# Two transformer layers: feed-forward, attention, low-rank attention and block-quantised feed-forward

A Trainium2 kernel in raw Bass, and a series of changes to it. Each change is traced through the code, then its result is given.

The activations stay in the SBUF tensor `x` while each engine's `program` runs the phases in one fixed order: feed-forward, projection, attention, a second feed-forward, a block-quantised feed-forward, then projection, attention and block-quantised feed-forward again, with semaphores as the only order between engines. In `ffn_phase`, ScalarE makes hidden slices 0 to `HA - 1` and VectorE makes slices `HA` to `HP - 1` in `h_sb`; VectorE also folds slices `HP` to 15 into `hsum` through the two `hv` buffers. The PE accumulates these slices into `bank[2 + par]` with diagonal weights `dw2`, and `hsum` with `ident`, while `par` alternates the buffers from unit to unit. In attention, SP stacks bf16 parts of q and k into `qst` and `kst`, VectorE takes row maxima, and the PE transposes them into `bank[3]` for ScalarE to copy into `nmT`. Weight quantisation steps for the later phase are interleaved into the passes of `dve_hidden`.

## The inputs

The reference program's inputs, by name, type and shape:

~~~text
L0_attn_x: float32 [8, 256, 128]
L0_attn_ocr_context: float32 [4, 256, 128]
L0_attn_Wq: float32 [128, 128]
L0_attn_bq: float32 [128]
L0_attn_Wk: float32 [128, 128]
L0_attn_bk: float32 [128]
L0_attn_Wv: float32 [128, 128]
L0_attn_bv: float32 [128]
L0_attn_Wo: float32 [128, 128]
L0_attn_bo: float32 [128]
L0_attn_ocr_bias: float32 [128]
L0_ffn_Win: float32 [128, 64]
L0_ffn_bin_: float32 [64]
L0_ffn_W1: float32 [64, 16]
L0_ffn_b1: float32 [64, 16]
L0_ffn_W2: float32 [64, 16]
L0_ffn_b2: float32 [64]
L0_ffn_Wout: float32 [64, 128]
L0_ffn_bout: float32 [128]
L1_attn_W_dq: float32 [64, 128]
L1_attn_W_uq: float32 [128, 64]
L1_attn_W_dkv: float32 [64, 128]
L1_attn_W_uk: float32 [128, 64]
L1_attn_W_uv: float32 [128, 64]
L1_attn_W_o: float32 [128, 128]
L1_ffn_w_gate: float32 [352, 128]
L1_ffn_w_up: float32 [352, 128]
L1_ffn_w_down: float32 [128, 352]
~~~

## The kernel

This version passes the check below. Parts that the changes do not touch are left out, as marked.

~~~python
import numpy as np
import concourse.bass as bass
from concourse import mybir
from contextlib import ExitStack
B, S, D = 8, 256, 128
P = 128
H, HD = 16, 8
NT = B * S // P
M, INNER = 64, 16
KVL, QL = 64, 64
FI = 352
BLK = 16
NPART = 3
NQK = NPART * NPART * HD
NST = NQK + NPART
EPS = 1e-5
BAND = 2
BAND_UNIT = 10.0
QSCALE = BAND_UNIT / HD ** 0.5
HH = H // 2
HA = 9
HP = 11
NEG = -1e30
ROUND = 1.5 * 2.0 ** 22
EXP_BITS = 0x7F800000
TIE_DOWN = 1.0 - 2.0 ** -22
PACKED = [("bin2", 1), ("w1", INNER), ("b1", INNER), ("w2", INNER), ("b2", 1), ("win", M), ("wout", D), ("bout", D),
          ("wqT", D), ("wkT", D), ("wvT", D), ("woT", D), ("bq", 1), ("ocr", 1), ("bk", 1), ("bv", D), ("bo", D),
          ("wuk", KVL), ("wuv", KVL), ("lwoT", D), ("wdn", FI)]
PACKED64 = [("wdq", D), ("wuqT", D), ("wdkv", D)]
PK_FFN = sum(w for _, w in PACKED[:8])
def build(nc, A, out_d):
    f32, bf16, i32 = mybir.dt.float32, mybir.dt.bfloat16, mybir.dt.int32
    ALU, ACT, AX = mybir.AluOpType, mybir.ActivationFunctionType, mybir.AxisListType
    ctx = ExitStack()
    sems = {}
    def sem(name):
        if name not in sems:
            sems[name] = ctx.enter_context(nc.semaphore(name))
        return sems[name]
    with ctx:
        def sb(name, shape, dt=f32):
            return ctx.enter_context(nc.sbuf_tensor(name, shape, dt))
        psum = ctx.enter_context(nc.psum_tensor("psum", [P, 8, 512], f32))
        bank = [psum[:, i] for i in range(8)]
        x = sb("x", [P, NT, D])
        ident = sb("ident", [P, P])
        identb = sb("identb", [P, P], bf16)
        bandm = sb("bandm", [P, P + BAND], bf16)
        bandm2 = sb("bandm2", [P, P + BAND], bf16)
        maskqk = sb("maskqk", [P, P], bf16)
        maskkq = sb("maskkq", [P, P], bf16)
        mhalf = sb("mhalf", [P, 4])
        band_f = sb("band_f", [P, P + 2 * BAND])
        mask_f = sb("mask_f", [P, P])
        mask_f2 = sb("mask_f2", [P, P])
        pk = sb("pk", [P, sum(w for _, w in PACKED)])
        pk64 = sb("pk64", [QL, sum(w for _, w in PACKED64)])
        def packed(tensor, layout, name):
            lo = sum(w for _, w in layout[:[k for k, _ in layout].index(name)])
            return tensor[:, lo:lo + dict(layout)[name]]
# ... lines 62 to 65 left out
        b2e = sb("b2e", [P, 1])
        dw2 = sb("dw2", [P, HP, P])
        hbout = sb("hbout", [P, D])
        wqT, wkT, wvT, woT, bq, ocr, bk, bv, bo = (packed(pk, PACKED, k) for k in ("wqT", "wkT", "wvT", "woT", "bq", "ocr", "bk", "bv", "bo"))
# ... lines 70 to 83 left out
        def two(name, shape, dt=f32):
            return [sb(f"{name}{i}", shape, dt) for i in range(2)]
# ... lines 86 to 100 left out
        q_dram = nc.dram_tensor("q_dram", (2, B, NPART, NPART, HD, H, S), bf16).ap()
        k_dram = nc.dram_tensor("k_dram", (2, B, NPART, HD, H, S), bf16).ap()
        v_all = sb("v_all", [P, NT, H, HD])
        v_b = two("v_b", [P, 2, H, 32])
        qst = [sb(f"qst{i}", [NST, HH, S], bf16) for i in range(4)]
        kst = [sb(f"kst{i}", [NST, HH, S], bf16) for i in range(4)]
        nm3 = two("nm3", [P, HH, 3])
        nm = two("nm", [P, HH, 2])
# ... lines 109 to 117 left out
        def quant_buffers(tag, width):
            return {k: sb(f"{tag}_{k}", [P, width]) for k in "vptq"} | \
                   {k: sb(f"{tag}_{k}", [P, width // BLK]) for k in ("am", "sc0", "sc1", "rr", "rs")}
# ... lines 121 to 129 left out
        def wait(eng, name, value):
            if isinstance(value, int) and value <= 0:
                return
            eng.wait_ge(sem(name), value)
        def step(eng, which, ph, k):
            for name, v in ph["entry"].get((which, k), []):
                eng.wait_ge(sem(name), v)
            if which in ph:
                ph[which](eng, k + ph["first"], k % 2, lambda lag: 0 <= k - lag < ph["n"])
        def loop(eng, which, ph, lo, hi):
            if which in ph:
                with eng.Fori(lo // 2, hi // 2) as i:
                    ph[which](eng, 2 * i + ph["first"], 0, lambda lag: True)
                    ph[which](eng, 2 * i + (ph["first"] + 1), 1, lambda lag: True)
        def tiles(lo, n):
            return x[:, bass.ds(lo, n)]
        def ln_stats(dve, nu, par, lo, nt, ready):
            wait(dve, *ready)
            wait(dve, "ln_xn", nu)
            for t in range(nt):
                last = nc.vector.bn_stats(stat[par][:, t], x[:, bass.ds(lo + t, 1)].rearrange("p a d -> p (a d)"))
            last.then_inc(sem("ln_stat"), 1)
            dve.wait_ge(sem("ln_stat"), nu + 1)
            nc.vector.memset(carrier[:], 0.0)
            for t in range(nt):
                last = nc.vector.bn_aggr(mv[par][:, t], stat[par][:, t])
            last.then_inc(sem("ln_mv"), 1)
            dve.wait_ge(sem("ln_mv"), nu + 1)
            nc.vector.tensor_scalar(veps[par][:, 0:nt], mv[par][:, 0:nt, 1], EPS, None, ALU.add).then_inc(sem("ln_veps"), 1)
        def ln_norm(dve, nu, par, lo, nt, readers):
            dve.wait_ge(sem("ln_rstd"), nu + 1)
            for name, v in readers:
                wait(dve, name, v)
            for t in range(nt):
                last = nc.vector.tensor_scalar(xn[par][:, t], x[:, bass.ds(lo + t, 1)].rearrange("p a d -> p (a d)"),
                                               mv[par][:, t, 0:1], rstd[par][:, t:t + 1], ALU.subtract, ALU.mult)
            last.then_inc(sem("ln_xn"), 1)
        def ln_pool(pool, nu, par, nt):
            pool.wait_ge(sem("ln_veps"), nu + 1)
            nc.gpsimd.tensor_tensor(rstd[par][:, 0:nt], veps[par][:, 0:nt], mhalf[:, 0:nt], ALU.pow).then_inc(sem("ln_rstd"), 1)
        def xT_pe(pe, nu, tu, par):
            pe.wait_ge(sem("ln_xn"), nu + 1)
            wait(pe, "xT_copied", tu)
            for t in range(4):
                last = nc.tensor.transpose(bank[0][:, t * P:(t + 1) * P], xn[par][:, t], ident[:])
            last.then_inc(sem("xT_ps"), 1)
        def xT_act(act, tu, par, reader, count):
            act.wait_ge(sem("xT_ps"), tu + 1)
            wait(act, reader, count)
            nc.scalar.activation(xT[par][:], bank[0], ACT.Copy).then_inc(sem("xT_copied"), 1)
        def bias_pool(pool, lo, nt, bias, ready, value, done):
            pool.wait_ge(sem(ready), value)
            nc.gpsimd.tensor_tensor(tiles(lo, nt), tiles(lo, nt), bias[:].unsqueeze(1).to_broadcast([P, nt, D]), ALU.add).then_inc(sem(done), 1)
        SPLIT_AT = 3
        def ffn_phase(inst, nu0, tu0, x_ready, entry, quantise={}):
            f0 = 4 * inst
            def pe_s(pe, u, par):
                pe.wait_ge(sem("xT_copied"), u + (tu0 - f0) + 1)
                wait(pe, "f_s", u)
                nc.tensor.matmul(bank[1][0:M, 0:256], win[:], xT[par][:, 0:256], start=True, stop=True)
                nc.tensor.matmul(bank[1][M:P, 0:256], win[:], xT[par][:, 256:512], start=True, stop=True).then_inc(sem("f_sps"), 1)
            def pe_g(pe, u, par, js):
                if js[0] == 0:
                    wait(pe, "f_g", u - 1)
                for j in js:
                    if j < HA:
                        pe.wait_ge(sem("f_ha"), u * HA + (j + 1))
                    elif j < HP:
                        pe.wait_ge(sem("f_hd"), u * (HP - HA) + (j - HA + 1))
                    else:
                        pe.wait_ge(sem("f_sum"), (u + 1) * (INNER - HP))
                    last = nc.tensor.matmul(bank[2 + par][:, 0:256], dw2[:, j] if j < HP else ident[:],
                                            h_sb[par][:, j] if j < HP else hsum[par][:], start=(j == 0), stop=(j == HP))
                if js[-1] == HP:
                    last.then_inc(sem("f_gps"), 1)
            def pe_out(pe, u, par):
                pe.wait_ge(sem("f_g"), u + 1)
                wait(pe, "f_x", u - 1)
                for t in range(4):
                    r = slice(M * (t // 2), M * (t // 2) + M)
                    last = nc.tensor.matmul(bank[4 + 2 * par + t // 2][:, (t % 2) * P:(t % 2) * P + P], g_sb[par][r, (t % 2) * P:(t % 2) * P + P],
                                            wout[r, :], start=True, stop=True)
                last.then_inc(sem("f_ops"), 1)
            def pe_body(pe, k, par, there):
                if there(0):
                    xT_pe(pe, k + (nu0 - f0), k + (tu0 - f0), par)
                if there(2):
                    pe_out(pe, k - 2, par)
                if there(1):
                    pe_g(pe, k - 1, 1 - par, range(0, SPLIT_AT))
                if there(0):
                    pe_s(pe, k, par)
                if there(1):
                    pe_g(pe, k - 1, 1 - par, range(SPLIT_AT, HP + 1))
            def act_body(act, k, par, there):
                if there(0):
                    u = k
                    xT_act(act, u + (tu0 - f0), par, "f_sps", u - 1)
                    act.wait_ge(sem("f_sps"), u + 1)
                    wait(act, "f_gps", u - 1)
                    wait(act, "f_hv", (u - 1) * (INNER - HP))
                    nc.scalar.activation(s_sb[par][:], bank[1][:, 0:256], ACT.Identity, bias=bin2[:, 0:1]).then_inc(sem("f_s"), 1)
                    act.wait_ge(sem("f_s"), u + 1)
                    for j in range(HA):
                        nc.scalar.activation(h_sb[par][:, j], s_sb[par][:], ACT.Relu, bias=b1[:, j:j + 1], scale=w1[:, j:j + 1]).then_inc(sem("f_ha"), 1)
                if there(1):
                    u = k - 1
                    act.wait_ge(sem("f_gps"), u + 1)
                    wait(act, "f_ops", u - 1)
                    nc.scalar.activation(g_sb[1 - par][:], bank[3 - par][:, 0:256], ACT.Copy).then_inc(sem("f_g"), 1)
            def dve_hidden(dve, u, par):
                ns = INNER - HP
                dve.wait_ge(sem("f_s"), u + 1)
                wait(dve, "f_gps", u - 1)
                def hidden(out, j):
                    return nc.vector.tensor_scalar(out, s_sb[par][:], w1[:, j:j + 1], nb1[:, j:j + 1], ALU.mult, ALU.max)
                for i in range(ns):
                    j = HP + i
                    wait(dve, "f_sum", u * ns + max(i - 1, 0))
                    hidden(hv[i % 2][:], j).then_inc(sem("f_hv"), 1)
                    if i < HP - HA:
                        hidden(h_sb[par][:, HA + i], HA + i).then_inc(sem("f_hd"), 1)
                    if u in quantise:
                        for n in range(2 * i, min(2 * i + 2, STEPS)):
                            weight_step(dve, quantise[u], n)
                    dve.wait_ge(sem("f_hv"), u * ns + (i + 1))
                    if i == 0:
                        ins = nc.vector.tensor_scalar(hsum[par][:], hv[i % 2][:], w2[:, j:j + 1], b2e[:, 0:1], ALU.mult, ALU.add)
                    else:
                        dve.wait_ge(sem("f_sum"), u * ns + i)
                        ins = nc.vector.scalar_tensor_tensor(hsum[par][:], hv[i % 2][:], w2[:, j:j + 1], hsum[par][:], ALU.mult, ALU.add)
                    ins.then_inc(sem("f_sum"), 1)
            def dve_body(dve, k, par, there):
                if there(0):
                    nu = k + (nu0 - f0)
                    ln_stats(dve, nu, par, 4 * (k - f0), 4, x_ready(k - f0))
                if there(0):
                    ln_norm(dve, nu, par, 4 * (k - f0), 4, [("xT_ps", k + (tu0 - f0) - 1)])
                if there(1):
                    dve_hidden(dve, k - 1, 1 - par)
                if there(2):
                    u = k - 2
                    dve.wait_ge(sem("f_ops"), u + 1)
                    dve.wait_ge(sem("f_xb"), u + 1)
                    xs = tiles(4 * (u - f0), 4).rearrange("p (a t) d -> p a (t d)", a=2)
                    nc.vector.scalar_tensor_tensor(xs, psum[:, 4 + 2 * par:6 + 2 * par, 0:2 * P], 0.5, xs, ALU.mult, ALU.add).then_inc(sem("f_x"), 1)
            def pool_body(pool, k, par, there):
                if there(0):
                    ln_pool(pool, k + (nu0 - f0), par, 4)
                if there(1) and k - 1 in quantise:
                    weight_pool(pool, quantise[k - 1])
                if there(0):
                    bias_pool(pool, 4 * (k - f0), 4, hbout, "ln_xn", k + (nu0 - f0) + 1, "f_xb")
            return dict(pe=pe_body, act=act_body, dve=dve_body, pool=pool_body, first=f0, n=4, entry=entry)
        NSAVE = 16 * 2 * (NPART + 1)
# ... lines 285 to 297 left out
            def saved(eng, u):
                wait(eng, f"p_dram{u % 2}", NSAVE * (u // 2 + 1))
# ... lines 300 to 313 left out
            def act_second(act, u, par, which, tag):
                act.wait_ge(sem(f"p_{tag}r"), u + 1)
                nc.scalar.activation(parts[which][par][:, :, 1], qk_r[which][:], ACT.Copy).then_inc(sem(f"p_{tag}2"), 1)
            def split_first(eng, ops, u, par, which, tag):
                eng.wait_ge(sem(f"p_{tag}f"), u + 1)
                wait(eng, f"p_{tag}parts", u)
                ops.tensor_tensor(qk_r[which][:], qk_f[which][par][:], parts[which][par][:, :, 0], ALU.subtract).then_inc(sem(f"p_{tag}r"), 1)
            def split_second(eng, ops, u, par, which, tag):
                eng.wait_ge(sem(f"p_{tag}2"), u + 1)
                ops.tensor_tensor(parts[which][par][:, :, 2], qk_r[which][:], parts[which][par][:, :, 1], ALU.subtract).then_inc(sem(f"p_{tag}parts"), 1)
# ... lines 324 to 348 left out
            def act_body(act, k, par, there):
                if there(1):
                    act_first(act, k - 1, 1 - par, 0, "q")
                    act_first(act, k - 1, 1 - par, 1, "k")
                if there(0):
                    xT_act(act, k + (tu0 - p0), par, "p_vps", k - 1)
                for n in prepare.get(k - p0, []):
                    act_prepared(act, n)
                if there(1):
                    act_second(act, k - 1, 1 - par, 0, "q")
                    act_second(act, k - 1, 1 - par, 1, "k")
# ... lines 360 to 378 left out
            def sp_body(sp, k, par, there):
                if there(2):
                    sp_save(sp, k - 2, par)
            return dict(pe=pe_body, act=act_body, dve=dve_body, pool=pool_body, sp=sp_body, first=p0, n=4, entry=entry)
        PR = HH // 2
        NSTACK = 16 * (1 + NPART)
        NROW = 16 * NPART
        def attn_phase(inst):
            l0 = inst == 0
            q0 = 4 * inst
            b0 = 8 * inst
            def heads(slot):
                return HH * (slot % 2)
            def sp_stack(sp, qd, slot):
                bpar = slot // 2
                el = bass.ds(2 * (qd - q0) + bpar, 1)
                wait(sp, "a_pv", PR * 4 * qd + PR * (slot - 3))
                hs = slice(heads(slot), heads(slot) + HH)
                sp.dma_start(qst[slot][0:NQK], q_dram[inst, el, :, :, :, hs].rearrange("a i j d h t -> (a i j d) h t")).then_inc(sem(f"a_stack{slot}"), 16)
                for i in range(NPART):
                    r = slice(i * NPART * HD, (i + 1) * NPART * HD)
                    sp.dma_start(kst[slot][r], k_dram[inst, el, :, :, hs].rearrange("a j d h t -> (a j d) h t")).then_inc(sem(f"a_stack{slot}"), 16)
            def pool_vb(pool, qd, bpar):
                wait(pool, "a_pv", PR * 4 * qd + PR * (2 * bpar - 2))
                nc.gpsimd.tensor_copy(v_b[bpar][:, :, :, 0:HD], v_all[:, bass.ds(4 * (qd - q0) + 2 * bpar, 2)]).then_inc(sem("a_vb"), 1)
            def sp_rows(sp, qd, slot):
                sp.wait_ge(sem("a_nTc"), 4 * qd + (slot + 1))
                for i in range(NPART):
                    sp.dma_start(qst[slot][NQK + i:NQK + i + 1].rearrange("o h (t q) -> o h t q", q=P),
                                 nmT[slot % 2][32 * i:32 * i + 2 * HH, :]).then_inc(sem(f"a_row{slot}"), 16)
            def pe_scores(pe, qd, slot, p):
                if p == 0:
                    pe.wait_ge(sem(f"a_stack{slot}"), NSTACK * (qd + 1))
                for e in range(2):
                    h = 2 * p + e
                    wait(pe, "a_max", HH * 4 * qd + (HH * slot + h - 1))
                    ps = bank[e]
                    q, k = qst[slot][0:NQK, h], kst[slot][0:NQK, h]
                    if l0:
                        nc.tensor.matmul(ps[:, 0:S], q[:, 0:P], k[:, 0:S], start=True, stop=True)
# ... lines 419 to 426 left out
            def pe_shifted(pe, qd, slot, p):
# ... lines 428 to 430 left out
                for e in range(2):
                    h = 2 * p + e
                    ps = bank[4 + 2 * (p % 2) + e]
                    q, k = qst[slot][:, h], kst[slot][:, h]
                    if l0:
                        nc.tensor.matmul(ps[:, 0:P + BAND], k[:, 0:P], q[:, 0:P + BAND], start=True, stop=False)
# ... lines 437 to 464 left out
            def pe_ouT(pe, qd, slot):
# ... lines 466 to 472 left out
                last.then_inc(sem("a_ouT"), 1)
            def pe_maxT(pe, qd, slot):
                pe.wait_ge(sem("a_nmp"), 4 * qd + (slot + 1))
                wait(pe, "a_nTc", 4 * qd + slot)
                wait(pe, "a_o", 4 * qd + (slot - 2))
                if l0 and slot % 2 == 0:
                    wait(pe, "a_y", 2 * qd + (slot // 2) - 1)
                nc.tensor.transpose(bank[3][0:NPART * 32, 0:P], nmp[slot % 2][:].rearrange("p i r -> p (i r)"), ident[:]).then_inc(sem("a_nT"), 1)
# ... lines 481 to 496 left out
            def act_maxT(act, qd, slot):
                act.wait_ge(sem("a_nT"), 4 * qd + (slot + 1))
                wait(act, f"a_row{(slot - 2) % 4}", NROW * (qd + (1 if slot >= 2 else 0)))
                nc.scalar.activation(nmT[slot % 2][:], bank[3][0:NPART * 32, 0:P], ACT.Copy).then_inc(sem("a_nTc"), 1)
            def act_ou(act, qd, slot):
                act.wait_ge(sem("a_pv"), PR * 4 * qd + PR * (slot + 1))
                wait(act, "a_ouT", 4 * qd + (slot - 1))
                nc.scalar.activation(ou[slot % 2][:].rearrange("p g t q -> p (g t q)"), bank[2], ACT.Copy).then_inc(sem("a_ou"), 1)
            def act_oT(act, qd, bpar):
                act.wait_ge(sem("a_oT"), 2 * qd + (bpar + 1))
                wait(act, "a_yps", 2 * qd + bpar)
                nc.scalar.activation(oT[:].rearrange("d t q -> d (t q)"), bank[3][:, 0:2 * P], ACT.Copy).then_inc(sem("a_oTc"), 1)
            def dve_max(dve, qd, slot, p):
                for e in range(2):
                    h = 2 * p + e
                    dve.wait_ge(sem("a_s"), HH * 4 * qd + (HH * slot + h + 1))
                    if l0:
                        nc.vector.tensor_reduce(nm[slot % 2][:, h], bank[e].rearrange("p (t k) -> p t k", t=2), AX.X, ALU.max,
                                                negate=True).then_inc(sem("a_max"), 1)
                    else:
                        nc.vector.tensor_reduce(nm3[slot % 2][:, h], bank[e][:, 0:3 * P].rearrange("p (t k) -> p t k", t=3), AX.X, ALU.max,
                                                negate=True).then_inc(sem("a_max"), 1)
            def dve_split(dve, qd, slot):
                u = 4 * qd + slot
                dve.wait_ge(sem("a_max"), HH * 4 * qd + HH * (slot + 1))
                if not l0:
                    nc.vector.tensor_copy(nm[slot % 2][:, :, 0], nm3[slot % 2][:, :, 0])
                    nc.vector.tensor_tensor(nm[slot % 2][:, :, 1], nm3[slot % 2][:, :, 1], nm3[slot % 2][:, :, 2], ALU.min).then_inc(sem("a_nm"), 1)
                    dve.wait_ge(sem("a_nm"), u - (4 * q0 - 1))
                m = nm[slot % 2][:].rearrange("p h t -> p (h t)")
                nc.vector.tensor_copy(nmb[:, 0], m).then_inc(sem("a_n1"), 1)
                dve.wait_ge(sem("a_n1"), u + 1)
                nc.vector.tensor_tensor(nmr[:], m, nmb[:, 0], ALU.subtract).then_inc(sem("a_n2"), 1)
                dve.wait_ge(sem("a_n2"), u + 1)
                nc.vector.tensor_copy(nmb[:, 1], nmr[:]).then_inc(sem("a_n3"), 1)
                dve.wait_ge(sem("a_n3"), u + 1)
                nc.vector.tensor_tensor(nmb[:, 2], nmr[:], nmb[:, 1], ALU.subtract).then_inc(sem("a_n4"), 1)
                dve.wait_ge(sem("a_n4"), u + 1)
                wait(dve, "a_nT", u - 1)
                nc.vector.tensor_copy(nmp[slot % 2][:, :, 0:2 * HH], nmb[:]).then_inc(sem("a_nmp"), 1)
            def dve_norm(dve, qd, slot):
# ... lines 538 to 543 left out
                if slot % 2 == 0:
                    if l0:
                        wait(dve, "a_oT", 2 * qd + slot // 2 - 1)
                    else:
                        wait(dve, "a_x", 2 * (qd - q0) + slot // 2 - 1)
                nc.vector.tensor_tensor(o_sb[slot // 2][:, :, heads(slot):heads(slot) + HH], ps[:, :, :, 0:HD],
                                        rsum[:].to_broadcast([P, 2, HH, HD]), ALU.mult).then_inc(sem("a_o"), 1)
            def dve_y(dve, qd, bpar):
                dve.wait_ge(sem("a_yps"), 2 * qd + (bpar + 1))
                xs = tiles(4 * (qd - q0) + 2 * bpar, 2)
                nc.vector.tensor_tensor(xs, bank[3][:, 0:2 * P].rearrange("p (t d) -> p t d", t=2), xs, ALU.add).then_inc(sem("a_y"), 1)
            def pool_x(pool, qd, bpar):
                pool.wait_ge(sem("a_o"), 4 * qd + (2 * bpar + 2))
                xs = tiles(4 * (qd - q0) + 2 * bpar, 2)
                nc.gpsimd.tensor_tensor(xs, xs, o_sb[bpar][:].rearrange("p t h d -> p t (h d)"), ALU.add).then_inc(sem("a_x"), 1)
            def neighbour(qd, slot, by):
                return (qd + (slot + by) // 4, (slot + by) % 4)
            def unit(eng, which, qd, slot, has_prev, has_1, has_2, has_3):
# ... lines 562 to 577 left out
                for p in range(PR):
                    if which == "pe":
# ... lines 580 to 586 left out
                        if p == 0 and has_1:
                            pe_maxT(eng, *n1)
                        if p == 1 and has_prev:
                            if has_1:
# ... lines 591 to 601 left out
                            act_maxT(eng, *n1)
                        if p == 2 and done and l0:
                            act_oT(eng, *db)
                    if which == "dve":
                        if has_2:
                            dve_max(eng, *n2, p)
                        if p == 1 and has_prev:
                            dve_norm(eng, *prev)
                if which == "dve":
                    if has_2:
                        dve_split(eng, *n2)
                    if done and l0:
                        dve_y(eng, *db)
            last = (q0 + 3, 3)
            def prefetch(eng, which):
                if which == "sp":
                    eng.wait_ge(sem("p_dram0"), NSAVE * (2 * inst + 1))
                    for slot in range(3):
                        sp_stack(eng, q0, slot)
            def front(eng, which):
                for name, v in {"pe": [("p_v", 4 * inst + 4), ("p_qf", 4 * inst + 4), ("p_kf", 4 * inst + 4)],
                                "pool": [("p_v", 4 * inst + 4)],
                                "sp": [("p_dram0", NSAVE * (2 * inst + 2)), ("p_dram1", NSAVE * (2 * inst + 2))]}.get(which, []):
                    eng.wait_ge(sem(name), v)
                for slot in range(2):
                    if which == "pe":
                        for p in range(PR):
                            pe_scores(eng, q0, slot, p)
                            if slot == 1 and p == 1:
                                pe_maxT(eng, q0, 0)
                    if which == "dve":
                        for p in range(PR):
                            dve_max(eng, q0, slot, p)
                        dve_split(eng, q0, slot)
                if which == "sp":
                    sp_rows(eng, q0, 0)
                if which == "act":
                    act_maxT(eng, q0, 0)
                if which == "pool":
                    pool_vb(eng, q0, 0)
            def quad(eng, which, n, beside):
                if n == 0:
                    for slot in range(4):
                        unit(eng, which, q0, slot, slot > 0, True, True, True)
                elif n == 1:
                    with eng.Fori(q0 + 1, q0 + 3) as i:
                        for slot in range(4):
                            unit(eng, which, i, slot, True, True, True, True)
                else:
                    for slot in range(4):
                        beside(slot)
                        unit(eng, which, q0 + 3, slot, True, slot < 3, slot < 2, slot < 1)
            def back(eng, which):
                if which == "pe":
                    pe_values(eng, *last, PR - 1)
                    pe_ouT(eng, *last)
                if which == "act":
                    act_ou(eng, *last)
                if which == "dve":
                    dve_norm(eng, *last)
                if l0:
                    if which == "pe":
                        pe_oT(eng, q0 + 3, 1)
                        pe_y(eng, q0 + 3, 1)
                    if which == "act":
                        act_oT(eng, q0 + 3, 1)
                    if which == "dve":
                        dve_y(eng, q0 + 3, 1)
                elif which == "pool":
                    pool_x(eng, q0 + 3, 1)
            return dict(prefetch=prefetch, front=front, quad=quad, back=back)
        STEPS = 8
        def quant_step(dve, n, src, width, bf, tag, count, par):
            nb = width // BLK
            def blocks(t):
                return t.rearrange("p (b k) -> p b k", k=BLK)
# ... lines 678 to 683 left out
            if n == 0:
                ins = nc.vector.tensor_reduce(am, blocks(src), AX.X, ALU.max, apply_absolute_value=True)
            elif n == 1:
                ins = nc.vector.tensor_scalar(sc, am, 1.0 / 6.0, 1e-12, ALU.mult, ALU.max)
            elif n == 2:
                ins = nc.vector.reciprocal(rr, sc)
# ... lines 690 to 695 left out
            elif n == 6:
                ins = nc.vector.tensor_scalar(p, p, 1.0, ROUND, ALU.max, ALU.mult)
            else:
                ins = nc.vector.tensor_tensor(t, p, v, ALU.add)
            ins.then_inc(sem(f"{tag}{n}"), 1)
        def quant_v_pool(pool, src, width, bf, tag, count):
            nb = width // BLK
            pool.wait_ge(sem(f"{tag}3"), count)
            nc.gpsimd.tensor_tensor(bf["v"][:, 0:width].rearrange("p (b k) -> p b k", k=BLK), src.rearrange("p (b k) -> p b k", k=BLK),
                                    bf["rs"][:, 0:nb].unsqueeze(2).to_broadcast([P, nb, BLK]), ALU.mult).then_inc(sem(f"{tag}4"), 1)
# ... lines 706 to 715 left out
        KB = (P, P, FI - 2 * P)
# ... lines 717 to 798 left out
            def pe_body(pe, k, par, there):
                if there(2):
                    pe_f(pe, k - 2, par)
                if there(4):
                    pe_o(pe, k - 4, par)
            def act_body(act, k, par, there):
                if there(2):
                    act_f(act, k - 2, par)
                if there(4):
                    act_o(act, k - 4, par)
            return dict(pe=pe_body, act=act_body, dve=dve_body, pool=pool_body, first=d0, n=8, entry=entry)
        NW = 3
        def by_width(t):
            return t[:].rearrange("j (h d) -> j d h", d=HD)
# ... lines 813 to 818 left out
        def pe_prepare(pe, n):
            if n >= len(products):
                return pe_transpose(pe, n)
            dst, lhsT, rhs, needs = products[n]
            wait(pe, "c_pc", max(needs, n - 1))
            nc.tensor.matmul(bank[6 + n % 2][0:dst.shape[0], 0:D], lhsT, rhs, start=True, stop=True).then_inc(sem("c_pe"), 1)
        def act_prepared(act, n):
# ... lines 826 to 836 left out
        def weight_pool(pool, c):
            src, width = weights[c]
            quant_v_pool(pool, src, width, hbuf, "hq", c + 1)
            quant_pool(pool, src, width, hbuf, "hq", c + 1, (c + 1) % 2, [])
# ... lines 841 to 847 left out
                    last = nc.tensor.transpose(out[:, b * P:b * P + KB[b]], (wgn, wun)[c][0:KB[b], b], ident[0:KB[b], 0:KB[b]])
                else:
                    last = nc.tensor.transpose(out[0:KB[b], b * P:(b + 1) * P], wdn[:, b * P:b * P + KB[b]], ident[:])
            last.then_inc(sem("c_pe"), 1)
        def act_transposed(act, n):
            c = n - len(products)
            ps = bank[6 + n % 2]
            if c < 2:
                nc.scalar.activation((wgT, wuT)[c][:], ps[:, 0:FI], ACT.Copy).then_inc(sem("c_pc"), 1)
            else:
                nc.scalar.activation(wdT[:, 0:2].rearrange("p c d -> p (c d)"), ps[:, 0:2 * D], ACT.Copy)
                nc.scalar.activation(wdT[0:KB[2], 2], ps[0:KB[2], 2 * D:3 * D], ACT.Copy).then_inc(sem("c_pc"), 1)
        def constants(eng, which, stage):
            g = nc.gpsimd
            if which != "pool":
                return
            if stage == 0:
                g.memset(mask_f[:], 0.0).then_inc(sem("c_m"), 1)
                g.memset(band_f[:], 1.0).then_inc(sem("c_b"), 1)
                eng.wait_ge(sem("c_m"), 1)
                g.affine_select(out=mask_f2[:], in_=mask_f[:], compare_op=ALU.is_ge, fill=NEG, base=0,
                                pattern=[[1, P]], channel_multiplier=-1).then_inc(sem("c_m"), 1)
                eng.wait_ge(sem("c_m"), 2)
                g.affine_select(out=mask_f[:], in_=mask_f[:], compare_op=ALU.is_ge, fill=NEG, base=0,
                                pattern=[[-1, P]], channel_multiplier=1).then_inc(sem("c_m"), 1)
                eng.wait_ge(sem("c_b"), 1)
                g.affine_select(out=band_f[:], in_=band_f[:], compare_op=ALU.is_ge, fill=0.0, base=0,
                                pattern=[[1, P + 2 * BAND]], channel_multiplier=-1).then_inc(sem("c_b"), 1)
                eng.wait_ge(sem("c_b"), 2)
                g.affine_select(out=band_f[:], in_=band_f[:], compare_op=ALU.is_ge, fill=0.0, base=2 * BAND,
                                pattern=[[-1, P + 2 * BAND]], channel_multiplier=1).then_inc(sem("c_b"), 1)
            if stage == 1:
                for i in range(2):
                    g.memset(v_b[i][:, :, :, HD:HD + 1], 1.0)
                    g.memset(v_b[i][:, :, :, HD + 1:], 0.0)
                    g.memset(nmp[i][:], 0.0)
            if stage == 2:
                g.memset(kst[3][:], 1.0).then_inc(sem("c_const"), 1)
        def biases(eng, which):
            if which != "sp":
                eng.wait_ge(sem("in_w"), NLOAD)
            if which == "dve":
                eng.wait_ge(sem("c_b"), 3)
                eng.wait_ge(sem("c_m"), 3)
                nc.vector.tensor_copy(identb[:], ident[:])
                nc.vector.tensor_copy(maskqk[:], mask_f[:])
                nc.vector.tensor_copy(maskkq[:], mask_f2[:])
                nc.vector.tensor_copy(bandm[:], band_f[:, BAND:P + 2 * BAND])
                nc.vector.tensor_copy(bandm2[:], band_f[:, 0:P + BAND]).then_inc(sem("c_masks"), 1)
                nc.vector.tensor_tensor(bqs[:], bq[:], ocr[:], ALU.add).then_inc(sem("c_q"), 1)
                eng.wait_ge(sem("c_q"), 1)
                nc.vector.tensor_scalar(bqs[:], bqs[:], QSCALE, None, ALU.mult).then_inc(sem("c_q"), 1)
            if which == "act":
                eng.wait_ge(sem("c_q"), 2)
            if which == "pe":
                eng.wait_ge(sem("c_masks"), 1)
        ffn_a = ffn_phase(0, 0, 0, lambda t: (f"in_x{t}", 16), {}, {1: 0, 2: 1, 3: 2})
        proj_a = proj_phase(0, 4, 4, lambda t: ("f_x", t + 1),
                            {("pe", 1): [("f_x", 3)],
                             ("pe", 2): [("f_x", 4)]},
                            {2: (0, 1, 2), 3: (3, 4, 5), 4: (6, 7, 8)})
        attn_a = attn_phase(0)
        ffn_b = ffn_phase(1, 8, 8, lambda t: ("a_y", 2 * (t + 1)),
                          {("pe", 0): [("a_max", HH * 16)],
                           ("pe", 1): [("a_y", 8), ("c_pc", len(products) + 3), ("a_exp", PR * 16)]})
        fp4_a = fp4_phase(0, 12, lambda t: ("f_x", 5) if isinstance(t, int) and t < 2 else ("f_x", 8),
                          {("pe", 2): [("f_x", 8)]})
        proj_b = proj_phase(1, 20, 12, lambda t: ("d_x", 1 + 2 * (t + 1)),
                            {("pe", 1): [("d_sg", 16), ("d_h", 16)],
                             ("pe", 2): [("d_hT", 8), ("d_x", 1 + 8)]}, {})
        attn_b = attn_phase(1)
        fp4_b = fp4_phase(1, 24, lambda t: ("a_x", t + 1) if isinstance(t, int) and t < 2 else ("a_x", 8),
                          {("pe", 2): [("a_max", HH * 32), ("a_o", 32)]})
        def program(eng, which):
            def run(ph, lo, hi):
                for k in range(lo, hi):
                    step(eng, which, ph, k)
            def both(ph, lo, hi, then):
                for k in range(lo, hi):
                    step(eng, which, ph, k)
                    step(eng, which, then, k - lo)
            def next_ffn(slot):
                if slot == 3 and which in ("dve", "pool"):
                    step(eng, which, ffn_b, 0)
            def next_fp4(slot):
                if slot >= 2:
                    step(eng, which, fp4_b, slot - 2)
            def attention(at, beside):
                at["front"](eng, which)
                for n in (0, 1, 3):
                    at["quad"](eng, which, n, beside)
                at["back"](eng, which)
            for k in range(4):
                step(eng, which, ffn_a, k)
                if k:
                    constants(eng, which, k - 1)
            if which == "sp":
                eng.wait_ge(sem("c_const"), 2)
            biases(eng, which)
            both(ffn_a, 4, 6, proj_a)
            run(proj_a, 2, 4)
            attn_a["prefetch"](eng, which)
            run(proj_a, 4, 6)
            attention(attn_a, next_ffn)
            if which in ("pe", "act"):
                step(eng, which, ffn_b, 0)
            run(ffn_b, 1, 3)
            both(ffn_b, 3, 6, fp4_a)
            run(fp4_a, 3, 4)
            loop(eng, which, fp4_a, 4, 8)
            run(fp4_a, 8, 9)
            both(fp4_a, 9, 12, proj_b)
            run(proj_b, 3, 4)
            attn_b["prefetch"](eng, which)
            run(proj_b, 4, 6)
            attention(attn_b, next_fp4)
            run(fp4_b, 2, 4)
            loop(eng, which, fp4_b, 4, 8)
            run(fp4_b, 8, 12)
        @block.sync
        def _(sp):
            xv = A["L0_attn_x"].rearrange("b (t p) d -> p (b t) d", p=P)
            sp.dma_start(x[:, 0:4], xv[:, 0:4]).then_inc(sem("in_x0"), 16)
            sp.dma_start(pk[:, 0:PK_FFN], A["packed"][:, 0:PK_FFN]).then_inc(sem("in_f"), 16)
            for c in range(1, 4):
                sp.dma_start(x[:, 4 * c:4 * c + 4], xv[:, 4 * c:4 * c + 4]).then_inc(sem(f"in_x{c}"), 16)
            sp.dma_start(pk[:, PK_FFN:], A["packed"][:, PK_FFN:]).then_inc(sem("in_w"), 16)
            sp.dma_start(pk64[:], A["packed64"]).then_inc(sem("in_w"), 16)
            sp.wait_ge(sem("c_wz"), 2)
            for dst, name in ((wgn, "L1_ffn_w_gate"), (wun, "L1_ffn_w_up")):
                sp.dma_start(dst[:, 0:2], A[name][0:2 * P].rearrange("(c p) k -> p c k", p=P)).then_inc(sem("in_w"), 16)
                sp.dma_start(dst[0:FI - 2 * P, 2], A[name][2 * P:FI]).then_inc(sem("in_w"), 16)
            program(sp, "sp")
            ov = out_d.rearrange("b (t p) d -> p (b t) d", p=P)
            for c in range(4):
                sp.wait_ge(sem("d_x"), 1 + 8 + 2 * (c + 1))
                sp.dma_start(ov[:, 4 * c:4 * c + 4], x[:, 4 * c:4 * c + 4]).then_inc(sem("out"), 16)
            sp.wait_ge(sem("out"), 4 * 16)
        NLOAD = 16 * (2 + 4)
        @block.gpsimd
        def _(pool):
            g = nc.gpsimd
            g.memset(ident[:], 0.0).then_inc(sem("c_z"), 1)
            pool.wait_ge(sem("c_z"), 1)
            g.affine_select(out=ident[:], in_=ident[:], compare_op=ALU.not_equal, fill=1.0, base=0,
                            pattern=[[-1, P]], channel_multiplier=1).then_inc(sem("c_id"), 1)
            g.memset(mhalf[:], -0.5).then_inc(sem("c_z"), 1)
            g.memset(wgn[:, 2], 0.0).then_inc(sem("c_wz"), 1)
            g.memset(wun[:, 2], 0.0).then_inc(sem("c_wz"), 1)
            for i in range(3):
                last = g.memset(kst[i][:], 1.0)
            last.then_inc(sem("c_const"), 1)
            pool.wait_ge(sem("c_z"), 2)
            pool.wait_ge(sem("c_hb"), 1)
            program(pool, "pool")
        @block.vector
        def _(dve):
            v = nc.vector
            dve.wait_ge(sem("c_id"), 1)
            dve.wait_ge(sem("in_f"), 16)
            v.tensor_scalar(nb1[:], b1[:], -1.0, None, ALU.mult).then_inc(sem("d_x"), 1)
            v.tensor_scalar(hbout[:], bout[:], 0.5, None, ALU.mult).then_inc(sem("c_hb"), 1)
            for j in range(HP):
                last = v.tensor_scalar(dw2[:, j], ident[:], w2[:, j:j + 1], None, ALU.mult)
            v.tensor_tensor(w2b1[:], w2[:], b1[:], ALU.mult).then_inc(sem("c_v"), 1)
            dve.wait_ge(sem("c_v"), 1)
            v.tensor_reduce(b2s[:], w2b1[:, HA:INNER], AX.X, ALU.add).then_inc(sem("c_v"), 1)
            dve.wait_ge(sem("c_v"), 2)
            v.tensor_tensor(b2e[:], b2[:], b2s[:], ALU.add).then_inc(sem("c_small"), 1)
            program(dve, "dve")
        @block.scalar
        def _(act):
            act.wait_ge(sem("c_small"), 1)
            program(act, "act")
        @block.tensor
        def _(pe):
            pe.wait_ge(sem("c_id"), 1)
            pe.wait_ge(sem("c_small"), 1)
            pe.wait_ge(sem("in_f"), 16)
            program(pe, "pe")
def pack(inputs):
    def two(a):
        return np.concatenate([a, a], axis=0)
    def by_width(a):
        return np.swapaxes(a.reshape(a.shape[:-1] + (H, HD)), -1, -2).reshape(a.shape)
    def rows(a):
        return np.broadcast_to(a[None, :], (P, a.shape[0]))
    g = {k: np.asarray(v) for k, v in inputs.items()}
# ... lines 1036 to 1044 left out
def kernel(**inputs):
# ... lines 1046 to 1051 left out
    A = {k: nc.dram_tensor(f"in_{k}", a.shape, mybir.dt.from_np(a.dtype), kind="ExternalInput").ap() for k, a in host.items()}
    out_d = nc.dram_tensor("out_x", (B, S, D), mybir.dt.float32, kind="ExternalOutput").ap()
# ... lines 1054 to 1056 left out
~~~

## The check

Each version is built for the chip and then run in the instruction-level simulator with its race detector on. The run must end, and the outputs must be finite and agree with the reference within bounds. A version can fail by a data race (a PSUM bank conflict among them), a semaphore race, a deadlock, NaN or inf, wrong values, a read of memory that it has not written, or a refusal by the build. The simulator fills memory that was never written with NaN and refuses most reads of bytes that still belong to an earlier tile.

## Change 1, to the kernel above

~~~diff
--- before.py
+++ after.py
@@ -245,7 +245,7 @@
                     return nc.vector.tensor_scalar(out, s_sb[par][:], w1[:, j:j + 1], nb1[:, j:j + 1], ALU.mult, ALU.max)
                 for i in range(ns):
                     j = HP + i
-                    wait(dve, "f_sum", u * ns + max(i - 1, 0))
+                    wait(dve, "f_sum", u * ns + (i - 1))
                     hidden(hv[i % 2][:], j).then_inc(sem("f_hv"), 1)
                     if i < HP - HA:
                         hidden(h_sb[par][:, HA + i], HA + i).then_inc(sem("f_hd"), 1)
~~~

The change replaces `max(i - 1, 0)` with `i - 1` in the `f_sum` wait of `dve_hidden`, so the awaited value at `i == 0` is one lower. Two things are to be checked: whether the previous unit's last read of `hv[0]` is ordered before the write at `i == 0`, and whether every later `i` awaits the reader of the `hv` buffer that it overwrites.

`ns` is 5, so a unit reads `hv[0]` in passes 0, 2 and 4 and `hv[1]` in passes 1 and 3. At `i == 0` the awaited value is `u` * 5 - 1, which is reached by pass 3 of the previous unit. The last read of `hv[0]` is the sum of pass 4, which brings `f_sum` to `u` * 5, so this wait does not cover it. Reader and writer are, however, both VectorE instructions, the reader earlier in program order. The Trainium skill's PSUM page makes VectorE's queue strict FIFO, so a wait of VectorE's own between the two, on the increment of a later VectorE instruction, also covers the sum. Such a wait stands between them: on `ln_stat` in `ln_stats`, or on `c_q` in `biases` before unit 3. Unit 0 asks for -1, which `wait` skips.

For `i` of 2 or more, the buffer's reader is pass `i - 2`, whose sum brings `f_sum` to `u` * 5 + `i` - 1, exactly the value awaited. At `i == 1` the value is `u` * 5, past the previous unit's pass 3, the last reader of `hv[1]`.

Verdict: it passes the check.

Result: the version passed the check.

## Change 2, to the kernel above

~~~diff
--- before.py
+++ after.py
@@ -19,7 +19,7 @@
 QSCALE = BAND_UNIT / HD ** 0.5
 HH = H // 2
 HA = 9
-HP = 11
+HP = 13
 NEG = -1e30
 ROUND = 1.5 * 2.0 ** 22
 EXP_BITS = 0x7F800000
~~~

The change raises `HP` from 11 to 13 and leaves `HA` at 9, so the ScalarE share is unchanged and the loop of `dve_hidden` has three passes. Two things are to be checked: whether those passes issue all `STEPS` calls of `weight_step` for each unit in `quantise`, and whether they produce all `HP - HA` slices of `h_sb` and `f_hd` increments that `pe_g` awaits.

`ns = INNER - HP` is now 3, so `i` runs 0 to 2. `range(2 * i, min(2 * i + 2, STEPS))` gives steps 0 to 5, and steps 6 and 7 are never issued for units 1, 2 and 3 of `quantise`. That is one fault, but it begins in unit 1.

`HP - HA` is 4, while one slice is made per pass under `if i < HP - HA`. Slices 9, 10 and 11 of `h_sb` are written, slice 12 never, and a unit adds three to `f_hd`. For `j` = 12 of unit 0, `pe_g` awaits `f_hd` at 4. The PE has already issued `pe_s` for unit 1 before this second `pe_g` call, so ScalarE can supply `f_s` for unit 1 and VectorE enters it.

Pass 0 of unit 1 writes slice 9 of the other buffer and raises `f_hd` to 4, ahead of its first `weight_step`. The PE's wait is then met by the wrong unit, and its matmul reads `h_sb[0][:, 12]`, which no instruction has written. This read precedes any use of the missing steps.

Verdict: it reads memory that it has not written, or goes out of bounds.

Result: the version read memory that it had not written, or went out of bounds.

~~~text
RuntimeError: Attempt to read data for sbuf tensor h_sb0 (id: 52) accessed memory that's uninitialized
~~~

## Change 3, to the kernel above

~~~diff
--- before.py
+++ after.py
@@ -18,7 +18,7 @@
 BAND_UNIT = 10.0
 QSCALE = BAND_UNIT / HD ** 0.5
 HH = H // 2
-HA = 9
+HA = 8
 HP = 11
 NEG = -1e30
 ROUND = 1.5 * 2.0 ** 22
@@ -180,7 +180,7 @@
         def bias_pool(pool, lo, nt, bias, ready, value, done):
             pool.wait_ge(sem(ready), value)
             nc.gpsimd.tensor_tensor(tiles(lo, nt), tiles(lo, nt), bias[:].unsqueeze(1).to_broadcast([P, nt, D]), ALU.add).then_inc(sem(done), 1)
-        SPLIT_AT = 3
+        SPLIT_AT = 1
         def ffn_phase(inst, nu0, tu0, x_ready, entry, quantise={}):
             f0 = 4 * inst
             def pe_s(pe, u, par):
@@ -635,6 +635,8 @@
                         dve_split(eng, q0, slot)
                 if which == "sp":
                     sp_rows(eng, q0, 0)
+                if which == "pe":
+                    pe_maxT(eng, q0, 0)
                 if which == "act":
                     act_maxT(eng, q0, 0)
                 if which == "pool":
~~~

The change lowers `HA` to 8 and `SPLIT_AT` to 1, and adds a call `pe_maxT(eng, q0, 0)` on the PE after the slot loop of `front`. Two things are to be checked: whether `dve_hidden` makes the `HP - HA` slices of `h_sb` that `pe_g` awaits through `f_hd`, and whether each `a_nT` increment matches one `act_maxT`, which reads `bank[3]` with no transpose writing it.

`HP - HA` is 3 and `ns` is 5, so passes 0 to 2 write slices 8, 9 and 10 and add three to `f_hd` per unit. `pe_g` awaits `u` * 3 + 1 to `u` * 3 + 3 for them. This place holds.

`front` already calls `pe_maxT(eng, q0, 0)` at `slot == 1 and p == 1`, which raises `a_nT` to 1. That releases `act_maxT`, which copies partitions 0 to 95 of `bank[3]` into `nmT[0]`. The added call transposes into the same 96 partitions. With `q0` = 0 and slot 0, its waits are `a_nmp` at 1, already met, `a_nTc` at 0, `a_o` at -2 and `a_y` at -1; the last three are skipped by `wait`. The printed wait of the intervening `pe_scores` calls, those at `p` of 2 and 3, is on `a_max`, which VectorE raises.

So the second PE write and the ScalarE read share a bank and quadrants unordered, which the Trainium skill's PSUM page calls a collision. The extra `a_nT` increment would also release slot 1's `act_maxT` one transpose early, but slot 0's read is met first.

Verdict: it fails with a data race.

Result: the version failed with a data race.

~~~text
PsumBankConflict: PSUM bank conflict (core 0): PE WRITE(psum) and the earlier Activation READ(psum) both use PSUM bank 3, partitions 0-31, and nothing orders them: the earlier instruction is Activation instruction #83 and engine PE is only synchronized with Activation instructions through #82. Two engines may not access one 2048-byte PSUM bank within the same 32-partition quadrant at the same time, reads included and whether or not their bytes overlap (here partitions 0-95 on Activation and 0-95 on PE): the bank is one single-ported RAM per partition and the hardware does not arbitrate. On trn2 the NEFF runs to completion and NRT reports TRAINIUM_NC_ERROR_TYPE_PSUM_COLLISION (NRT_EXEC_COMPLETED_WITH_ERR, code 1004), a colliding read can return corrupted data and a colliding Activation or DVE write is mostly dropped; measured for every pairing of a PE write, an Activation read or write and a DVE read or write in one block, clean across quadrants and across banks. Order the two with a semaphore wait, or put them on different banks. (neuron-cc's scheduler fences such pairs, in a pass concourse does not run; Tile serializes the accesses to each PSUM bank.)
[cut]
~~~

## Change 4, to the kernel above

~~~diff
--- before.py
+++ after.py
@@ -18,8 +18,8 @@
 BAND_UNIT = 10.0
 QSCALE = BAND_UNIT / HD ** 0.5
 HH = H // 2
-HA = 9
-HP = 11
+HA = 10
+HP = 12
 NEG = -1e30
 ROUND = 1.5 * 2.0 ** 22
 EXP_BITS = 0x7F800000
@@ -180,7 +180,7 @@
         def bias_pool(pool, lo, nt, bias, ready, value, done):
             pool.wait_ge(sem(ready), value)
             nc.gpsimd.tensor_tensor(tiles(lo, nt), tiles(lo, nt), bias[:].unsqueeze(1).to_broadcast([P, nt, D]), ALU.add).then_inc(sem(done), 1)
-        SPLIT_AT = 3
+        SPLIT_AT = 1
         def ffn_phase(inst, nu0, tu0, x_ready, entry, quantise={}):
             f0 = 4 * inst
             def pe_s(pe, u, par):
@@ -635,6 +635,8 @@
                         dve_split(eng, q0, slot)
                 if which == "sp":
                     sp_rows(eng, q0, 0)
+                if which == "pe":
+                    pe_maxT(eng, q0, 0)
                 if which == "act":
                     act_maxT(eng, q0, 0)
                 if which == "pool":
~~~

The change raises `HA` to 10 and `HP` to 12, lowers `SPLIT_AT` to 1, and adds a PE call `pe_maxT(eng, q0, 0)` after the slot loop of `front`. Two things are to be checked: whether the `a_nT` count stays at one per slot, so that `act_maxT` reads a finished and undisturbed `bank[3]`, and whether the four passes of `dve_hidden` issue all `STEPS` calls of `weight_step`.

`pe_maxT(eng, q0, 0)` is now issued twice by the PE in `front`: once at `slot == 1 and p == 1`, once after the slot loop. Slot 0 thus contributes two to `a_nT`, while `act_maxT(eng, q0, 0)` awaits only 1. The first transpose lets ScalarE start reading `bank[3][0:NPART * 32, 0:P]`, 96 partitions.

The second transpose writes those partitions again. In the first attention phase `q0` is 0, so its `wait(pe, "a_nTc", 4 * qd + slot)` asks for 0 and is skipped; `a_o` and `a_y` ask for -2 and -1, and `a_nmp` at 1 was met before. The wait that would name ScalarE's copy is therefore empty. A PE write and a ScalarE read meet in one bank and quadrant, which the Trainium skill's PSUM page says the hardware does not arbitrate. The surplus count would next let slot 1's `act_maxT` pass at 2 before its own transpose, but the clash on slot 0 comes earlier.

At the other place, `ns` is 4, and passes 0 to 3 issue steps 0 to 7, all `STEPS`. That place holds.

Verdict: it fails with a data race.

Result: the version failed with a data race.

~~~text
PsumBankConflict: PSUM bank conflict (core 0): PE WRITE(psum) and the earlier Activation READ(psum) both use PSUM bank 3, partitions 0-31, and nothing orders them: the earlier instruction is Activation instruction #91 and engine PE is only synchronized with Activation instructions through #90. Two engines may not access one 2048-byte PSUM bank within the same 32-partition quadrant at the same time, reads included and whether or not their bytes overlap (here partitions 0-95 on Activation and 0-95 on PE): the bank is one single-ported RAM per partition and the hardware does not arbitrate. On trn2 the NEFF runs to completion and NRT reports TRAINIUM_NC_ERROR_TYPE_PSUM_COLLISION (NRT_EXEC_COMPLETED_WITH_ERR, code 1004), a colliding read can return corrupted data and a colliding Activation or DVE write is mostly dropped; measured for every pairing of a PE write, an Activation read or write and a DVE read or write in one block, clean across quadrants and across banks. Order the two with a semaphore wait, or put them on different banks. (neuron-cc's scheduler fences such pairs, in a pass concourse does not run; Tile serializes the accesses to each PSUM bank.)
[cut]
~~~

## Change 5, to the kernel above

~~~diff
--- before.py
+++ after.py
@@ -18,7 +18,7 @@
 BAND_UNIT = 10.0
 QSCALE = BAND_UNIT / HD ** 0.5
 HH = H // 2
-HA = 9
+HA = 8
 HP = 11
 NEG = -1e30
 ROUND = 1.5 * 2.0 ** 22
@@ -180,7 +180,7 @@
         def bias_pool(pool, lo, nt, bias, ready, value, done):
             pool.wait_ge(sem(ready), value)
             nc.gpsimd.tensor_tensor(tiles(lo, nt), tiles(lo, nt), bias[:].unsqueeze(1).to_broadcast([P, nt, D]), ALU.add).then_inc(sem(done), 1)
-        SPLIT_AT = 3
+        SPLIT_AT = 1
         def ffn_phase(inst, nu0, tu0, x_ready, entry, quantise={}):
             f0 = 4 * inst
             def pe_s(pe, u, par):
~~~

The change lowers `HA` from 9 to 8, which moves one hidden slice from ScalarE to VectorE, and lowers `SPLIT_AT` from 3 to 1. Two things are to be checked: whether `dve_hidden` produces `HP - HA` slices of `h_sb` per unit with the `f_hd` counts that `pe_g` awaits, and whether `b2e` restores the bias term for exactly the slices that VectorE computes.

`HP - HA` is 3 and `ns = INNER - HP` is 5. Passes 0, 1 and 2 satisfy `i < HP - HA` and write slices 8, 9 and 10 of `h_sb[par]`, each adding one to `f_hd`. For `j` = 8, 9 and 10, `pe_g` awaits `u` * 3 + 1, + 2 and + 3, so production and waits agree. ScalarE's loop makes eight `f_ha` increments for `j` 0 to 7. The two `pe_g` calls take 0 and then 1 to 11, so every `j` up to `HP` comes once, with `start` at 0 and `stop` at 11. The first call awaits `f_ha` at `u` * 8 + 1, which needs the `pe_s` of the step before and not the one that follows the call.

VectorE's `hidden` computes max(w1 * s, -b1), which is the Relu less b1. Its slices are 8 to 10 in `h_sb` and 11 to 15 in `hsum`. `b2s` reduces `w2b1[:, HA:INNER]`, columns 8 to 15, and `b2e` enters `hsum` once, at `i == 0`. ScalarE's slices 0 to 7 carry `bias=b1[:, j:j + 1]` themselves, so each bias is counted once.

Verdict: it passes the check.

Result: the version passed the check.

## Change 6, on top of change 5

~~~diff
--- before.py
+++ after.py
@@ -18,8 +18,8 @@
 BAND_UNIT = 10.0
 QSCALE = BAND_UNIT / HD ** 0.5
 HH = H // 2
-HA = 8
-HP = 11
+HA = 10
+HP = 12
 NEG = -1e30
 ROUND = 1.5 * 2.0 ** 22
 EXP_BITS = 0x7F800000
@@ -245,7 +245,7 @@
                     return nc.vector.tensor_scalar(out, s_sb[par][:], w1[:, j:j + 1], nb1[:, j:j + 1], ALU.mult, ALU.max)
                 for i in range(ns):
                     j = HP + i
-                    wait(dve, "f_sum", u * ns + max(i - 1, 0))
+                    wait(dve, "f_sum", u * ns + (i - 1))
                     hidden(hv[i % 2][:], j).then_inc(sem("f_hv"), 1)
                     if i < HP - HA:
                         hidden(h_sb[par][:, HA + i], HA + i).then_inc(sem("f_hd"), 1)
~~~

The change sets `HA` to 10 and `HP` to 12, and replaces `max(i - 1, 0)` with `i - 1` in the `f_sum` wait of `dve_hidden`. Two things are to be checked: whether the four passes still issue all `STEPS` calls of `weight_step`, and whether the value awaited at `i == 0` covers the previous unit's last read of `hv[0]`.

`ns = INNER - HP` is 4, so `i` runs 0 to 3 and `range(2 * i, min(2 * i + 2, STEPS))` yields 0-1, 2-3, 4-5 and 6-7. All eight steps are issued for each unit in `quantise`. `HP - HA` is 2, and passes 0 and 1 make slices 10 and 11 with two `f_hd` increments, the counts that `pe_g` awaits for those `j`. `b2s` reduces columns 10 to 15, matching VectorE's six slices.

With four passes, a unit reads `hv[0]` in passes 0 and 2 and `hv[1]` in passes 1 and 3. The sum of pass 2 in unit `u - 1` brings `f_sum` to (`u` - 1) * 4 + 3, which is `u` * 4 - 1. That is the value awaited at `i == 0`, so the last read of `hv[0]` is complete before the write. At `i == 1` the wait is for `u` * 4, which pass 3, the last reader of `hv[1]`, reaches. At `i` of 2 and 3 the wait is for `u` * 4 + `i` - 1, the count after pass `i - 2`. In unit 0 the value -1 is skipped by `wait`, with no earlier reader.

Verdict: it passes the check.

Result: the version passed the check.

## Change 7, on top of change 5

~~~diff
--- before.py
+++ after.py
@@ -216,7 +216,7 @@
                 if there(2):
                     pe_out(pe, k - 2, par)
                 if there(1):
-                    pe_g(pe, k - 1, 1 - par, range(0, SPLIT_AT))
+                    pe_g(pe, k - 1, 1 - par, range(0, HP // 2))
                 if there(0):
                     pe_s(pe, k, par)
                 if there(1):
~~~

The change makes the first `pe_g` call in `pe_body` take `range(0, HP // 2)`, while the second call keeps `range(SPLIT_AT, HP + 1)`. Two things are to be checked: whether the `f_ha` counts awaited before `pe_s` can be reached without that `pe_s`, and whether the two calls together accumulate each `j` from 0 to `HP` exactly once into `bank[2 + par]`.

`HP` is 11 here, so the first call covers `j` 0 to 4. With `HA` = 8 these are all ScalarE slices, and the highest wait is `f_ha` at `u` * 8 + 5, for the unit of the previous step. Those increments come from ScalarE after the `f_s` of that unit, which needs the previous step's `pe_s`. They are reachable before the current `pe_s`, so the first place holds.

`SPLIT_AT` is 1 in the version it starts from, and the second call still runs `range(SPLIT_AT, HP + 1)`, which is `j` 1 to 11. Slices 1, 2, 3 and 4 are therefore issued in both calls. Only `j` = 0 has `start` set, so the repeated matmuls add to the partial sum in `bank[2 + par]`; the `pe_s` between the calls writes `bank[1]` and clears nothing there.

The sum holds `dw2[:, 1]` to `dw2[:, 4]` times their hidden slices twice, and the rest once. Every slice read is written and every wait is met, so the run ends. `g_sb` takes the inflated sum, `pe_out` projects it, and the `f_x` update adds it to `x`, so the values are wrong.

Verdict: it gives wrong values.

Result: the version gave wrong values.

~~~text
output 0 (8, 256, 128): relative error 5.212e-01 (under 2e-2 is asked for); farthest at (3, 20, 36): -12.705156326293945 for 10.277727127075195
~~~

## Change 8, on top of change 5

~~~diff
--- before.py
+++ after.py
@@ -220,7 +220,7 @@
                 if there(0):
                     pe_s(pe, k, par)
                 if there(1):
-                    pe_g(pe, k - 1, 1 - par, range(SPLIT_AT, HP + 1))
+                    pe_g(pe, k - 1, 1 - par, range(HP // 2, HP + 1))
             def act_body(act, k, par, there):
                 if there(0):
                     u = k
~~~

The change makes the second `pe_g` call in `pe_body` take `range(HP // 2, HP + 1)`, while the first call keeps `range(0, SPLIT_AT)`. Two things are to be checked: whether the two calls together accumulate each `j` from 0 to `HP` exactly once into `bank[2 + par]`, and whether `f_gps` is signalled only after every reader of `h_sb[par]` and `hsum[par]` has been issued.

`SPLIT_AT` is 1 and `HP` is 11 in the version it starts from. The first call thus takes `j` = 0 alone, and the changed call takes `range(5, 12)`, `j` 5 to 11. `j` = 1, 2, 3 and 4 appear in neither. `bank[2 + par]` starts at `j` = 0, adds slices 5 to 10 and then `hsum` at 11. Four of the sixteen hidden slices, which ScalarE has computed into `h_sb[par]`, are never multiplied by `dw2` and never reach the sum.

`f_gps` is raised by the matmul at `js[-1] == HP`, the last of the second call. PE matmuls complete in program order, so every issued reader of `h_sb[par]` and `hsum[par]` has finished by then. The omitted slices have no reader at all. `j` = 5 awaits `f_ha` at `u` * 8 + 6, and `j` = 8 to 10 await `f_hd` up to `u` * 3 + 3, counts that ScalarE and VectorE reach. This place holds, and nothing stalls.

The loss is in the arithmetic: `act_body` copies the partial sum into `g_sb`, `pe_out` projects it through `wout`, and the `f_x` update adds it to `x`, so the outputs are wrong.

Verdict: it gives wrong values.

Result: the version gave wrong values.

~~~text
output 0 (8, 256, 128): relative error 5.270e-01 (under 2e-2 is asked for); farthest at (1, 229, 113): 2.2370944023132324 for -19.3225040435791
~~~
